# A change to a kernel

A Trainium2 kernel in Tile for eight cores. Each change is traced through the code before it is run; then its result is given, and at the end why.

## The inputs

From the reference program:

~~~python
kernel_name = 'mk_flamingo_gated_d1_seqx_r4_d9c9ec'
~~~

The reference program's inputs, by name, type and shape, before any split over the cores:

~~~text
x: bfloat16 [4, 512, 512]
ctx_1024: bfloat16 [4, 512, 256]
g_xattn: bfloat16 [1]
g_ffn: bfloat16 [1]
L0_xattn_Wq: bfloat16 [128, 256]
L0_xattn_bq: bfloat16 [128]
L0_xattn_Wk: bfloat16 [128, 256]
L0_xattn_bk: bfloat16 [128]
L0_ffn_Wr: bfloat16 [64, 512]
L0_ffn_router_bias: bfloat16 [64]
L0_ffn_affinity: bfloat16 [64, 4]
L0_ffn_te_W1: bfloat16 [256, 512]
L0_ffn_te_b1: bfloat16 [256]
L0_ffn_te_W2: bfloat16 [4, 256]
L0_ffn_te_b2: bfloat16 [4]
L0_ffn_Wg: bfloat16 [64, 512, 128]
L0_ffn_Wu: bfloat16 [64, 512, 128]
L0_ffn_Wd: bfloat16 [64, 128, 512]
L0_ffn_Sg: bfloat16 [2, 512, 512]
L0_ffn_Su: bfloat16 [2, 512, 512]
L0_ffn_Sd: bfloat16 [2, 512, 512]
~~~

## The kernel

This version passes the check below.

~~~python
import numpy as np
import concourse.bass as bass
from concourse import mybir
from concourse.libnrt import (
    PhysicalAddress,
    get_dma_mask_from_physical,
    logical_to_physical_core_id,
)
from concourse.kernels.custom_comms.operand import DstId, remote_transfer
from concourse.masks import make_identity
dt = mybir.dt
BF, FH, F32 = dt.bfloat16, dt.float16, dt.float32
ACT = mybir.ActivationFunctionType
ALU = mybir.AluOpType
AX = mybir.AxisListType
ENG = mybir.EngineType
NT = 4
P = 128
EL = 32
CAP = 24
NG = 8
GE = 4
NX = 4
XPOS = 8
LV = -(-P // CAP) - 1
EDGES = (0, 256, 384, 512)
NQ = len(EDGES) - 1
def input_shard_spec():
    b = ("core_a", "core_b")
    return {
        "x": (b, None, None),
        "ctx_1024": (b, None, None),
        "L0_ffn_Wg": ("hbm", None, None),
        "L0_ffn_Wu": ("hbm", None, None),
        "L0_ffn_Wd": ("hbm", None, None),
        "L0_ffn_Sg": ("hbm", None, None),
        "L0_ffn_Su": ("hbm", None, None),
        "L0_ffn_Sd": ("hbm", None, None),
    }
def kernel(tc, ins, outs):
    nc = tc.nc
    with (
        tc.sbuf_pool(name="keep", bufs=1) as keep,
        tc.psum_pool(name="ps", bufs=1) as ps,
        tc.manual_schedule(engines={ENG.PE, ENG.DVE, ENG.Activation}),
    ):
        body(tc, nc, ins, outs[0], keep, ps)
def body(tc, nc, ins, out, keep, ps):
    I = {k.replace("L0_xattn_", "").replace("L0_ffn_", ""): v for k, v in ins.items()}
    sync, act, pool, dve, pe = nc.sync, nc.scalar, nc.gpsimd, nc.vector, nc.tensor
    mid_cm = tc.sbuf_pool(name="mid", bufs=1)
    mid = mid_cm.__enter__()
    attn_cm = tc.sbuf_pool(name="attn", bufs=1)
    ap = attn_cm.__enter__()
    def PT(shape, dtype, tag):
        return ps.tile(shape, dtype, name=tag, tag=tag, bufs=4 if tag == "acc" else 2)
    def pbc(a, n=P):
        return a.partition_broadcast(n)
    def row(a):
        return a.rearrange("(o n) -> o n", o=1)
    idb = keep.tile([P, P], BF, name="idb")
    make_identity(nc, idb[:])
    idh = keep.tile([P, P], FH, name="idh")
    make_identity(nc, idh[:])
    ctx_sb = ap.tile([P, NT, 256], BF, name="ctx_sb")
    wq_sb = ap.tile([P, 256], BF, name="wq_sb")
    wk_sb = ap.tile([P, 256], BF, name="wk_sb")
    x_sb = ap.tile([P, NT, 512], BF, name="x_sb")
    act.dma_start(out=wq_sb[:], in_=I["Wq"][:, :])
    act.dma_start(out=wk_sb[:], in_=I["Wk"][:, :])
    for t in range(0, NT, 2):
        sync.dma_start(out=ctx_sb[:, t:t + 2], in_=I["ctx_1024"][0, t * P:t * P + 256, :].rearrange("(t p) c -> p t c", p=P))
    for t in range(0, NT, 2):
        sync.dma_start(out=x_sb[:, t:t + 2], in_=I["x"][0, t * P:t * P + 256, :].rearrange("(t p) c -> p t c", p=P))
    warm = keep.tile([P, 1], F32, name="warm")
    dve.memset(warm[:], 0.0)
    act.activation(out=warm[:], in_=warm[:], func=ACT.Exp)
    zero = ap.tile([P, 512], BF, name="zero")
    dve.memset(zero[:], 0.0)
    def keep_warm(n, tag="acc"):
        pz = PT([P, 512], F32, tag)
        for _ in range(n):
            pe.matmul(pz[:], lhsT=zero[:, :P], rhs=zero[:], start=True, stop=True)
    keep_warm(5)
    bqk = ap.tile([P, 2], BF, name="bqk")
    act.dma_start(out=bqk[:, 0:1], in_=I["bq"][:].rearrange("(p o) -> p o", o=1))
    act.dma_start(out=bqk[:, 1:2], in_=I["bk"][:].rearrange("(p o) -> p o", o=1))
    w1_sb = ap.tile([P, 2, 512], BF, name="w1_sb")
    w2_sb = ap.tile([4, 256], BF, name="w2_sb")
    b1_sb = ap.tile([1, 256], BF, name="b1_sb")
    b2_sb = ap.tile([1, 4], BF, name="b2_sb")
    g2 = keep.tile([P, 2], BF, name="g2")
    sync.dma_start(out=g2[:, 0:1], in_=pbc(I["g_xattn"][:]))
    sync.dma_start(out=g2[:, 1:2], in_=pbc(I["g_ffn"][:]))
    sync.dma_start(out=w1_sb[:], in_=I["te_W1"][:, :].rearrange("(c p) d -> p c d", p=P))
    sync.dma_start(out=w2_sb[:], in_=I["te_W2"][:, :])
    sync.dma_start(out=b1_sb[:], in_=row(I["te_b1"][:]))
    sync.dma_start(out=b2_sb[:], in_=row(I["te_b2"][:]))
    mhalf = keep.tile([P, NT], F32, name="mhalf")
    pool.memset(mhalf[:], -0.5)
    h = (pool.partition_id()) % 2
    wr_sb = ap.tile([64, 512], BF, name="wr_sb")
    rb_sb = ap.tile([P, 64], BF, name="rb_sb")
    af_sb = ap.tile([P, 64, 4], BF, name="af_sb")
    for i, off in ((0, h * 32), (1, 32 - h * 32)):
        pool.dma_start(out=wr_sb[i * 32:(i + 1) * 32, :], in_=I["Wr"][bass.ds(off, 32), :])
        pool.dma_start(out=rb_sb[:, i * 32:(i + 1) * 32], in_=pbc(I["router_bias"][bass.ds(off, 32)]))
        pool.dma_start(out=af_sb[:, i * 32:(i + 1) * 32, :], in_=pbc(I["affinity"][bass.ds(off, 32), :]))
    sg_sb = keep.tile([P, 4, 512], BF, name="sg_sb")
    su_sb = keep.tile([P, 4, 512], BF, name="su_sb")
    sd_sb = keep.tile([P, 4, 512], BF, name="sd_sb", tag="sd")
    sync.dma_start(out=sg_sb[:], in_=I["Sg"][0, :, :].rearrange("(p k) f -> p k f", k=4))
    sync.dma_start(out=su_sb[:], in_=I["Su"][0, :, :].rearrange("(p k) f -> p k f", k=4))
    wg_all = keep.tile([P, EL, 4, 128], BF, name="wg_all")
    wu_all = keep.tile([P, EL, 4, 128], BF, name="wu_all")
    wd_all = keep.tile([P, EL, 512], BF, name="wd_all")
    for g in range(NG):
        es = slice(g * GE, (g + 1) * GE)
        sync.dma_start(out=wg_all[:, es], in_=I["Wg"][es, :, :].rearrange("e (p k) f -> p e k f", k=4))
        sync.dma_start(out=wu_all[:, es], in_=I["Wu"][es, :, :].rearrange("e (p k) f -> p e k f", k=4))
        sync.dma_start(out=wd_all[:, es], in_=I["Wd"][es, :, :].rearrange("e f d -> f e d"))
        if g == 0:
            sync.dma_start(out=sd_sb[:], in_=I["Sd"][0, :, :].rearrange("(j p) d -> p j d", p=P))
    ups = keep.tile([P, P], FH, name="ups")
    pool.memset(ups[:], 1.0)
    pool.affine_select(out=ups[:], in_=ups[:], compare_op=ALU.is_gt, fill=0.0, base=0,
                       pattern=[[1, P]], channel_multiplier=-1)
    one1 = keep.tile([P, P], FH, name="one1")
    pool.memset(one1[:], 1.0)
    avg = keep.tile([P, 1], FH, name="avg")
    pool.memset(avg[:], 1.0 / 512)
    ctab = np.zeros((P, 32 + 32 + LV + NX + 40 + NX * EL), np.float32)
    ctab[:, :32] = np.where(np.arange(32) < CAP, np.arange(1, 33), -1.0)
    ctab[:, 32:64] = np.arange(32)
    ctab[:, 64:64 + LV] = CAP * np.arange(1, LV + 1)
    ctab[:, 64 + LV:64 + LV + NX] = np.arange(1, NX + 1)
    ctab[:, 64 + LV + NX:104 + LV + NX] = NX * np.arange(40)
    ctab[:, 104 + LV + NX:] = (np.arange(EL) * EL ** np.arange(NX)[:, None]).reshape(-1)
    iota_t = nc.inline_tensor(ctab)
    consts = keep.tile([P, ctab.shape[1]], F32, name="consts")
    pool.dma_start(out=consts[:], in_=iota_t[:, :])
    iota = consts[:, 0:32]
    eidx = consts[:, 32:64]
    lvls = consts[:, 64:64 + LV]
    xidx = consts[:, 64 + LV:64 + LV + NX]
    rnds = consts[:, 64 + LV + NX:104 + LV + NX]
    epack = consts[:, 104 + LV + NX:].rearrange("p (x e) -> p x e", x=NX)
    flat = keep.tile([P, NT, 512], FH, name="flat")
    flatT = keep.tile([P, 4, 512], FH, name="flatT", tag="fT")
    x1h = keep.tile([P, NT, 512], FH, name="x1h")
    tg = keep.tile([P, 2], F32, name="tg")
    wsel = keep.tile([P, NT, EL], F32, name="wsel")
    pos1 = keep.tile([P, NT, EL], F32, name="pos1")
    cumf = keep.tile([P, LV, EL], F32, name="cumf")
    rbase = keep.tile([P, 1], F32, name="rbase")
    nr_i = keep.tile([1, 1], dt.int32, name="nr_i")
    hsh = keep.tile([P, 4, 512], BF, name="hsh", tag="hsh")
    ctxT = ap.tile([P, 2, 512], BF, name="ctxT")
    wqT = ap.tile([P, 2, P], BF, name="wqT")
    wkT = ap.tile([P, 2, P], BF, name="wkT")
    qT = ap.tile([P, 512], F32, name="qT")
    kT = ap.tile([P, 512], F32, name="kT")
    bqkf = ap.tile([P, 2], F32, name="bqkf")
    pw = PT([P, 4, P], BF, "w")
    for c in range(2):
        pe.transpose(pw[:, c, :], wq_sb[:, c * P:(c + 1) * P], idb[:])
    for c in range(2):
        pe.transpose(pw[:, 2 + c, :], wk_sb[:, c * P:(c + 1) * P], idb[:])
    pcs = []
    for c in range(2):
        pc = PT([P, 4, P], BF, "gu")
        for t in range(NT):
            pe.transpose(pc[:, t, :], ctx_sb[:, t, c * P:(c + 1) * P], idb[:])
        pcs.append(pc)
    act.copy(out=wqT[:], in_=pw[:, 0:2, :])
    dve.tensor_copy(out=wkT[:], in_=pw[:, 2:4, :])
    act.copy(out=ctxT[:, 0, :], in_=pcs[0][:].rearrange("p t f -> p (t f)"))
    dve.tensor_copy(out=ctxT[:, 1, :], in_=pcs[1][:].rearrange("p t f -> p (t f)"))
    dve.tensor_copy(out=bqkf[:], in_=bqk[:])
    xln = ap.tile([P, NT, 512], FH, name="xln")
    mv = ap.tile([P, NT, 2], F32, name="mv")
    def ln1_stats(t):
        st = ap.tile([P, 6], F32, name=f"st{t}")
        dve.bn_stats(out=st[:], in_=x_sb[:, t, :])
        dve.bn_aggr(out=mv[:, t, :], in_=st[:])
    pq = PT([P, 512], F32, "w")
    pk = PT([P, 512], F32, "gu")
    for c in range(2):
        pe.matmul(pk[:], lhsT=wkT[:, c, :], rhs=ctxT[:, c, :], start=c == 0, stop=c == 1)
    for c in range(2):
        pe.matmul(pq[:], lhsT=wqT[:, c, :], rhs=ctxT[:, c, :], start=c == 0, stop=c == 1)
    ln1_stats(0)
    act.activation(out=kT[:, 256:], in_=pk[:, 256:], func=ACT.Identity, bias=bqkf[:, 1:2])
    dve.tensor_scalar(out=kT[:, :256], in0=pk[:, :256], scalar1=bqkf[:, 1:2], scalar2=None, op0=ALU.add)
    act.activation(out=qT[:, :256], in_=pq[:, :256], func=ACT.Identity, bias=bqkf[:, 0:1])
    dve.tensor_scalar(out=qT[:, 256:], in0=pq[:, 256:], scalar1=bqkf[:, 0:1], scalar2=None, op0=ALU.add)
    act.activation(out=tg[:], in_=g2[:], func=ACT.Tanh)
    en = []
    for m in range(NT):
        p_ = PT([P, 512], F32, "acc")
        pe.matmul(p_[:], lhsT=qT[:, m * P:(m + 1) * P], rhs=kT[:], start=True, stop=True)
        en.append(p_)
    rs1_ = ap.tile([P, NT], F32, name="rs1_")
    ve1 = ap.tile([P, NT], F32, name="ve1")
    def ln1_rstd(a, b):
        pool.tensor_scalar(out=ve1[:, a:b], in0=mv[:, a:b, 1], scalar1=1e-5, scalar2=None, op0=ALU.add)
        pool.tensor_tensor(out=rs1_[:, a:b], in0=ve1[:, a:b], in1=mhalf[:, a:b], op=ALU.pow)
    def ln1_apply(t):
        dve.tensor_scalar(out=xln[:, t, :], in0=x_sb[:, t, :], scalar1=mv[:, t, 0:1], scalar2=rs1_[:, t:t + 1],
                          op0=ALU.subtract, op1=ALU.mult)
    attT = ap.tile([P, 4, 512], FH, name="attT")
    xlnT = ap.tile([P, 4, 512], FH, name="xlnT")
    nm = ap.tile([P, NT], F32, name="nm")
    zs = ap.tile([P, NT], F32, name="zs")
    rz = ap.tile([P, NT], F32, name="rz")
    prs, p16s = [], []
    def soft_max(m):
        dve.tensor_reduce(out=nm[:, m:m + 1], in_=en[m][:], axis=AX.X, op=ALU.max, negate=True)
        pr = ap.tile([P, 512], F32, name="pr", tag="pr", bufs=2)
        act.activation(out=pr[:], in_=en[m][:], func=ACT.Exp, bias=nm[:, m:m + 1], accum_out=zs[:, m:m + 1])
        prs.append(pr)
    def soft_scale(m):
        dve.reciprocal(out=rz[:, m:m + 1], in_=zs[:, m:m + 1])
        p16 = ap.tile([P, 512], FH, name="p16", tag="p16", bufs=2)
        dve.tensor_scalar(out=p16[:], in0=prs[m][:], scalar1=rz[:, m:m + 1], scalar2=None, op0=ALU.mult)
        px = PT([P, 4, P], FH, "w")
        for n in range(4):
            pe.transpose(px[:, n, :], p16[:, n * P:(n + 1) * P], idh[:])
        (act.copy if m != 2 else dve.tensor_copy)(out=attT[:, :, m * P:(m + 1) * P], in_=px[:])
    wrT = ap.tile([P, 4, 64], BF, name="wrT")
    w2T = ap.tile([P, 2, 4], BF, name="w2T")
    w1T = ap.tile([P, 4, 2, P], BF, name="w1T")
    def tr_w1(c):
        pw = PT([P, 4, P], BF, "gu")
        for k in range(4):
            pe.transpose(pw[:, k, :], w1_sb[:, c, k::4], idb[:])
        return lambda: act.copy(out=w1T[:, :, c, :], in_=pw[:])
    def tr_wr():
        pw = PT([P, 4, 64], BF, "gu")
        for k in range(4):
            pe.transpose(pw[:, k, :], wr_sb[:, k::4], idb[:64, :64])
        act.copy(out=wrT[:], in_=pw[:])
        pw = PT([P, 2, 4], BF, "gu")
        for c in range(2):
            pe.transpose(pw[:, c, :], w2_sb[:, c * P:(c + 1) * P], idb[:4, :4])
        act.copy(out=w2T[:], in_=pw[:])
    def xln_tr(k, eng):
        px = PT([P, 4, P], FH, "gu")
        for t in range(NT):
            pe.transpose(px[:, t, :], xln[:, t, k * P:(k + 1) * P], idh[:])
        eng(out=xlnT[:, k, :], in_=px[:].rearrange("p t f -> p (t f)"))
    ev0 = tr_w1(0)
    ev1 = tr_w1(1)
    ln1_stats(1)
    ln1_rstd(0, 2)
    soft_max(0)
    soft_max(1)
    ev0()
    ln1_stats(2)
    soft_scale(0)
    soft_max(2)
    ev1()
    ln1_stats(3)
    ln1_rstd(2, 4)
    soft_scale(1)
    soft_max(3)
    ln1_apply(0)
    ln1_apply(1)
    soft_scale(2)
    ln1_apply(2)
    ln1_apply(3)
    soft_scale(3)
    xln_tr(0, dve.tensor_copy)
    xln_tr(1, act.copy)
    xln_tr(2, dve.tensor_copy)
    xln_tr(3, act.copy)
    tr_wr()
    xm = [PT([P, 512], F32, "acc") for _ in range(NT)]
    for t in range(NT):
        for n in range(4):
            pe.matmul(xm[t][:, :256], lhsT=xlnT[:, n, t * P:(t + 1) * P], rhs=attT[:, n, :256], start=n == 0, stop=n == 3)
    act.activation(out=warm[:], in_=warm[:], func=ACT.Gelu)
    x1 = ap.tile([P, NT, 512], F32, name="x1")
    sx = ap.tile([P, NT, 4], F32, name="sx")
    pmean = PT([P, 4], F32, "gu")
    for t in range(NT):
        for n in range(4):
            pe.matmul(xm[t][:, 256:], lhsT=xlnT[:, n, t * P:(t + 1) * P], rhs=attT[:, n, 256:], start=n == 0, stop=n == 3)
    def x1_sum(t):
        pm = xm[t]
        dve.scalar_tensor_tensor(out=x1[:, t, :], in0=pm[:], scalar=tg[:, 0:1], in1=x_sb[:, t, :],
                                 op0=ALU.mult, op1=ALU.add, accum_out=sx[:, t, 0:1])
        dve.tensor_scalar(out=sx[:, t, 1:2], in0=sx[:, t, 0:1], scalar1=-1.0 / 512, scalar2=None, op0=ALU.mult)
        sq = ap.tile([P, 512], F32, name="sq", tag="sq", bufs=1)
        act.activation(out=sq[:], in_=x1[:, t, :], func=ACT.Square, bias=sx[:, t, 1:2], accum_out=sx[:, t, 2:3])
        pool.tensor_scalar(out=sx[:, t, 2:3], in0=sx[:, t, 2:3], scalar1=1.0 / 512, scalar2=1e-5, op0=ALU.mult, op1=ALU.add)
        pool.tensor_tensor(out=sx[:, t, 3:4], in0=sx[:, t, 2:3], in1=mhalf[:, 0:1], op=ALU.pow)
    def x1_norm(t):
        dve.tensor_scalar(out=flat[:, t, :], in0=x1[:, t, :], scalar1=sx[:, t, 1:2], scalar2=sx[:, t, 3:4],
                          op0=ALU.add, op1=ALU.mult)
        for k in range(4):
            pe.matmul(pmean[:, k:k + 1], lhsT=flat[:, t, k::4], rhs=avg[:], start=t == 0 and k == 0,
                      stop=t == NT - 1 and k == 3, skip_group_check=True)
        px = PT([P, 4, P], FH, "w")
        for k in range(4):
            pe.transpose(px[:, k, :], flat[:, t, k::4], idh[:])
        return px
    def x1_tr(t, px):
        (act.copy if t < 3 else dve.tensor_copy)(out=flatT[:, :, t * P:(t + 1) * P], in_=px[:])
    dve.memset(pmean[:], 0.0)
    keep_warm(6, "gu")
    x1_sum(0)
    x1_sum(1)
    x1_sum(2)
    px0 = x1_norm(0)
    x1_sum(3)
    x1_tr(0, px0)
    px1 = x1_norm(1)
    x1_tr(1, px1)
    px2 = x1_norm(2)
    x1_tr(2, px2)
    px3 = x1_norm(3)
    meanT = ap.tile([P, 4], FH, name="meanT")
    dve.tensor_copy(out=meanT[:], in_=pmean[:])
    ph1 = PT([P, 2], F32, "gu")
    for c in range(2):
        for k in range(4):
            pe.matmul(ph1[:, c:c + 1], lhsT=w1T[:, k, c, :], rhs=meanT[:, k:k + 1], start=k == 0, stop=False)
        pe.matmul(ph1[:, c:c + 1], lhsT=b1_sb[0:1, c * P:(c + 1) * P], rhs=one1[0:1, 0:1], start=False, stop=True)
    h1 = ap.tile([P, 2], FH, name="h1")
    act.activation(out=h1[:], in_=ph1[:], func=ACT.Gelu)
    x1_tr(3, px3)
    afh = ap.tile([P, 64, 4], F32, name="afh")
    pool.tensor_scalar(out=afh[:], in0=af_sb[:], scalar1=0.5, scalar2=None, op0=ALU.mult)
    plg = PT([P, NT, 64], F32, "acc")
    for t in range(NT):
        for k in range(4):
            pe.matmul(plg[:, t, :], lhsT=flatT[:, k, t * P:(t + 1) * P], rhs=wrT[:, k, :], start=k == 0, stop=k == 3)
    ptl = PT([P, 4], F32, "gu")
    for c in range(2):
        pe.matmul(ptl[:], lhsT=h1[:, c:c + 1].to_broadcast([P, P]), rhs=w2T[:, c, :], start=c == 0, stop=False)
    pe.matmul(ptl[:], lhsT=one1[0:1, :], rhs=b2_sb[0:1, :], start=False, stop=True)
    sh_ps = {}
    def shared_mm(j, which, tag):
        w_ = (sg_sb, su_sb)[which]
        p_ = PT([P, 512], F32, tag)
        for k in range(4):
            pe.matmul(p_[:], lhsT=w_[:, k, j * P:(j + 1) * P], rhs=flatT[:, k, :], start=k == 0, stop=k == 3)
        sh_ps[j, which] = p_
    def shared_act(j):
        sl = mid.tile([P, 512], F32, name="sls", tag="sls", bufs=1)
        act.activation(out=sl[:], in_=sh_ps[j, 0][:], func=ACT.Silu)
        dve.scalar_tensor_tensor(out=hsh[:, j, :], in0=sl[:], scalar=tg[:, 1:2], in1=sh_ps[j, 1][:],
                                 op0=ALU.mult, op1=ALU.mult)
    shared_mm(0, 0, "acc")
    shared_mm(0, 1, "acc")
    tnm = ap.tile([P, 1], F32, name="tnm")
    dve.tensor_reduce(out=tnm[:], in_=ptl[:], axis=AX.X, op=ALU.max, negate=True)
    te = ap.tile([P, 4], F32, name="te")
    tz = ap.tile([P, 1], F32, name="tz")
    act.activation(out=te[:], in_=ptl[:], func=ACT.Exp, bias=tnm[:], accum_out=tz[:])
    for t in range(NT):
        act.mul(out=x1h[:, t, :], in_=x1[:, t, :], mul=0.5)
    rbf = mid.tile([P, 64], F32, name="rbf")
    pool.tensor_copy(out=rbf[:], in_=rb_sb[:])
    dom = mid.tile([P, 64], F32, name="dom")
    domt = mid.tile([P, 64, 4], F32, name="domt")
    dve.tensor_tensor(out=domt[:], in0=afh[:], in1=te[:].unsqueeze(1).broadcast_to([P, 64, 4]), op=ALU.mult)
    trz = mid.tile([P, 1], F32, name="trz")
    dve.reciprocal(out=trz[:], in_=tz[:])
    dve.tensor_reduce(out=dom[:], in_=domt[:], axis=AX.X, op=ALU.add)
    domb = ap.tile([P, 64], F32, name="domb")
    dve.scalar_tensor_tensor(out=domb[:], in0=dom[:], scalar=trz[:], in1=rb_sb[:], op0=ALU.mult, op1=ALU.add)
    se = mid.tile([P, NT, 64], F32, name="se")
    dve.tensor_tensor(out=se[:], in0=plg[:], in1=domb[:].unsqueeze(1).broadcast_to([P, NT, 64]), op=ALU.add)
    lg = mid.tile([P, NT, 64], F32, name="lg")
    pool.tensor_tensor(out=lg[:], in0=se[:], in1=rbf[:].unsqueeze(1).broadcast_to([P, NT, 64]), op=ALU.subtract)
    t8 = mid.tile([P, NT, 8], F32, name="t8")
    for t in range(NT):
        dve.max(out=t8[:, t, :], in_=se[:, t, :])
    mloc = mid.tile([P, NT, EL], FH, name="mloc")
    dve.tensor_tensor(out=mloc[:], in0=se[:, :, :EL], in1=t8[:, :, 3:4].broadcast_to([P, NT, EL]), op=ALU.is_ge)
    ppos = PT([P, NT, EL], F32, "gu")
    pe.matmul(ppos[:], lhsT=ups[:], rhs=mloc[:], start=True, stop=True)
    lmx = mid.tile([P, NT], F32, name="lmx")
    dve.tensor_reduce(out=lmx[:], in_=lg[:], axis=AX.X, op=ALU.max, negate=True)
    mk = mid.tile([P, NT, 64], FH, name="mk")
    dve.tensor_tensor(out=mk[:], in0=se[:], in1=t8[:, :, 3:4].broadcast_to([P, NT, 64]), op=ALU.is_ge)
    dve.scalar_tensor_tensor(out=pos1[:], in0=ppos[:], scalar=1.0, in1=mloc[:], op0=ALU.add, op1=ALU.mult)
    def make_sel(pos, eng):
        s = keep.tile([P, GE, NT, 32], FH, name="sel", tag="sel", bufs=3)
        eng.tensor_tensor(
            out=s[:],
            in0=pos.rearrange("p t e -> p e t").unsqueeze(3).broadcast_to([P, GE, NT, 32]),
            in1=iota.unsqueeze(1).unsqueeze(1).broadcast_to([P, GE, NT, 32]),
            op=ALU.is_equal)
        return s
    sel0 = make_sel(pos1[:, :, 0:GE], dve)
    pcnt = PT([P, NT, EL], F32, "gu")
    pe.matmul(pcnt[:], lhsT=one1[:], rhs=mloc[:], start=True, stop=True)
    shared_mm(1, 0, "acc")
    ee = mid.tile([P, NT, 64], F32, name="ee")
    s2 = mid.tile([P, NT], F32, name="s2")
    em = mid.tile([P, NT, 64], F32, name="em")
    s1 = mid.tile([P, NT], F32, name="s1")
    rs1 = mid.tile([P, NT], F32, name="rs1")
    ce = mid.tile([P, EL], F32, name="ce")
    def w_logits():
        for t in range(NT):
            act.activation(out=ee[:, t, :], in_=lg[:, t, :], func=ACT.Exp, bias=lmx[:, t:t + 1],
                           accum_out=s2[:, t:t + 1])
        pool.tensor_tensor(out=em[:], in0=ee[:], in1=mk[:], op=ALU.mult)
    def w_weights():
        dve.tensor_reduce(out=s1[:], in_=em[:], axis=AX.X, op=ALU.add)
        dve.scalar_tensor_tensor(out=s1[:], in0=s2[:], scalar=1e-8, in1=s1[:], op0=ALU.mult, op1=ALU.add)
        dve.reciprocal(out=rs1[:], in_=s1[:])
        dve.tensor_scalar(out=rs1[:], in0=rs1[:], scalar1=tg[:, 1:2], scalar2=None, op0=ALU.mult)
        pool.tensor_tensor(out=wsel[:], in0=em[:, :, :EL], in1=rs1[:].unsqueeze(2).broadcast_to([P, NT, EL]), op=ALU.mult)
    def x_count():
        dve.tensor_reduce(out=ce[:], in_=pcnt[:].rearrange("p t e -> p e t"), axis=AX.X, op=ALU.max)
    def x_list():
        fl = mid.tile([P, LV, EL], F32, name="fl")
        dve.tensor_tensor(out=fl[:], in0=ce[:].unsqueeze(1).broadcast_to([P, LV, EL]),
                          in1=lvls.unsqueeze(2).broadcast_to([P, LV, EL]), op=ALU.is_gt)
        cu = mid.tile([P, LV, EL], F32, name="cu")
        f2 = fl[:].rearrange("p j e -> p (j e)")
        dve.tensor_tensor_scan(out=cu[:].rearrange("p j e -> p (j e)"), data0=f2, data1=f2, initial=0.0,
                               op0=ALU.add, op1=ALU.max)
        pool.tensor_tensor(out=cumf[:], in0=cu[:], in1=fl[:], op=ALU.mult)
        nrf = mid.tile([P, 40], F32, name="nrf")
        dve.tensor_scalar(out=nrf[:], in0=rnds, scalar1=cu[:, LV - 1, EL - 1:EL], scalar2=None, op0=ALU.is_lt)
        nrs = mid.tile([1, 1], F32, name="nrs")
        dve.tensor_reduce(out=nrs[:], in_=nrf[0:1, :], axis=AX.X, op=ALU.add)
        dve.tensor_copy(out=nr_i[:], in_=nrs[:])
        pool.memset(rbase[:], 0.0)
    attn_cm.__exit__(None, None, None)
    with tc.sbuf_pool(name="moe", bufs=1) as mp:
        rx = [mp.tile([P, 7, NT, EDGES[q + 1] - EDGES[q]], BF, name=f"rx{q}") for q in range(NQ)]
        packs = {}
        def packed(kind, n):
            shape, dtype = ([GE, NT, 32], BF) if kind == "hb" else ([GE, P], FH)
            if n == "f" or n >= 6:
                if kind not in packs:
                    tag = "hsh" if kind == "hb" else "sd"
                    packs[kind] = keep.tile([P, 4] + shape, dtype, name=f"{kind}p", tag=tag)
                    if kind == "hb":
                        pool.memset(packs[kind][:, :, :, :, CAP:], 0.0)
                return packs[kind][:, 3 if n == 'f' else n - 6]
            t_ = (mid if n < 2 else mp).tile([P] + shape, dtype, name=f"{kind}{n}")
            if kind == "hb":
                pool.memset(t_[:, :, :, CAP:], 0.0)
            return t_[:]
        def shared_down(t):
            pe.matmul(acc[t][:], lhsT=idh[:], rhs=x1h[:, t, :], start=True, stop=False, skip_group_check=True)
            for j in range(4):
                pe.matmul(acc[t][:], lhsT=hsh[:, j, t * P:(t + 1) * P], rhs=sd_sb[:, j, :],
                          start=False, stop=False, skip_group_check=True)
        class Group:
            def __init__(self, n, pos, wts, weights, sel=None, eng=None):
                self.hb = packed("hb", n)
                self.ST = packed("ST", n)
                self.weights = weights
                self.wts = wts
                self.sel = sel if sel is not None else make_sel(pos, eng or dve)
                self.XT = mid.tile([P, 4, GE, NT, CAP], FH, name="XT", tag="XT", bufs=2)
            def gather(self, k):
                px = PT([P, GE, NT, CAP], F32, "w")
                for t in range(NT):
                    pe.matmul(px[:, :, t, :], lhsT=flat[:, t, k::4], rhs=self.sel[:, :, t, :CAP],
                              start=True, stop=True)
                (dve.tensor_copy if k > 1 else act.copy)(
                    out=self.XT[:, k].rearrange("p e t s -> p (e t s)"), in_=px[:].rearrange("p e t s -> p (e t s)"))
            def gu_start(self):
                self.pgu = [PT([P, GE, NT * CAP], F32, "gu") for _ in range(2)]
            def gu_mm(self, q, e):
                w_ = self.weights(e)[q]
                for k in range(4):
                    pe.matmul(self.pgu[q][:, e], lhsT=w_[:, k, :],
                              rhs=self.XT[:, k, e].rearrange("p t s -> p (t s)"), start=k == 0, stop=k == 3)
            def gu_silu(self):
                self.sl = mid.tile([P, GE, NT * CAP], F32, name="sl", tag="sl", bufs=1)
                act.activation(out=self.sl[:], in_=self.pgu[0][:], func=ACT.Silu)
            def gu_mul(self):
                dve.tensor_tensor(out=self.hb[:, :, :, :CAP],
                                  in0=self.sl[:].rearrange("p e (t s) -> p e t s", t=NT),
                                  in1=self.pgu[1][:].rearrange("p e (t s) -> p e t s", t=NT), op=ALU.mult)
            def y_start(self, lo, hi):
                self.lo, self.hi, self.w = lo, hi, hi - lo
                self.Y = mp.tile([P, GE, self.w], BF, name="Y", tag="Y", bufs=6)
            def y(self, e0, tag="w", eng=0):
                n = 512 // self.w
                py = PT([P, n, self.w], F32, tag)
                for i in range(n):
                    pe.matmul(py[:, i], lhsT=self.hb[:, e0 + i].rearrange("p t s -> p (t s)"),
                              rhs=self.weights(e0 + i)[2][:, self.lo:self.hi], start=True, stop=True)
                (act.copy if eng else dve.tensor_copy)(out=self.Y[:, e0:e0 + n, :], in_=py[:])
            def make_selw(self):
                self.selw = mid.tile([P, GE, NT, 32], FH, name="selw", tag="selw", bufs=2)
                self.selw_inst = pool.tensor_tensor(
                    out=self.selw[:], in0=self.sel[:],
                    in1=self.wts.rearrange("p t e -> p e t").unsqueeze(3).broadcast_to([P, GE, NT, 32]),
                    op=ALU.mult)
            def st(self):
                pst = PT([P, GE, P], FH, "w")
                for e in range(GE):
                    pe.transpose(pst[:, e, :], self.selw[:, e].rearrange("p t s -> p (t s)"), idh[:])
                act.copy(out=self.ST, in_=pst[:])
            def combine(self, lo, hi, last=False):
                for e in range(GE):
                    for t in range(NT):
                        r = slice(t * 32, t * 32 + 32)
                        pe.matmul(acc[t][:, lo:hi], lhsT=self.ST[r, e, :], rhs=self.Y[r, e, lo - self.lo:hi - self.lo],
                                  start=False, stop=last and e == GE - 1,
                                  tile_position=(t * 32, 0), skip_group_check=True)
        def base_group(g, sel=None, eng=None):
            es = slice(g * GE, g * GE + GE)
            return Group(g, pos1[:, :, es], wsel[:, :, es],
                         lambda e: (wg_all[:, g * GE + e], wu_all[:, g * GE + e], wd_all[:, g * GE + e, :]), sel, eng)
        def extra_list():
            cr = mp.tile([P, LV, EL], F32, name="cr")
            pool.tensor_scalar(out=cr[:], in0=cumf[:], scalar1=rbase[:], scalar2=None, op0=ALU.subtract)
            oh = mp.tile([P, NX, LV, EL], FH, name="oh")
            dve.tensor_tensor(out=oh[:], in0=cr[:].unsqueeze(1).broadcast_to([P, NX, LV, EL]),
                              in1=xidx.unsqueeze(2).unsqueeze(3).broadcast_to([P, NX, LV, EL]), op=ALU.is_equal)
            ohe = mp.tile([P, NX, EL], F32, name="ohe")
            dve.tensor_reduce(out=ohe[:], in_=oh[:].rearrange("p x j e -> p x e j"), axis=AX.X, op=ALU.add)
            pool.tensor_tensor(out=oh[:], in0=oh[:],
                               in1=lvls.unsqueeze(1).unsqueeze(3).broadcast_to([P, NX, LV, EL]), op=ALU.mult)
            bx = mp.tile([P, NX], F32, name="bx")
            tmp = mp.tile([P, NX, EL], F32, name="tmpe")
            pool.tensor_tensor(out=tmp[:], in0=ohe[:], in1=epack, op=ALU.mult)
            big = mp.tile([P, NT, NX, EL], FH, name="big")
            bigw = mp.tile([P, NT, NX, EL], FH, name="bigw")
            for t in range(NT):
                pool.tensor_tensor(out=big[:, t], in0=ohe[:], in1=pos1[:, t].unsqueeze(1).broadcast_to([P, NX, EL]), op=ALU.mult)
                pool.tensor_tensor(out=bigw[:, t], in0=ohe[:], in1=wsel[:, t].unsqueeze(1).broadcast_to([P, NX, EL]), op=ALU.mult)
            pool.tensor_scalar(out=rbase[:], in0=rbase[:], scalar1=float(NX), scalar2=None, op0=ALU.add)
            return oh, bx, tmp, big, bigw
        def extra_weights(lst, at):
            oh, bx, tmp, big, bigw = lst
            ex = mp.tile([1, 1], dt.int32, name="ex")
            exf = mp.tile([1, 1], F32, name="exf")
            dve.tensor_reduce(out=exf[:], in_=tmp[0:1].rearrange("p x e -> p (x e)"), axis=AX.X, op=ALU.add)
            dve.tensor_copy(out=ex[:], in_=exf[:])
            ids = nc.values_load(ex[0:1, 0:1], engines=[ENG.SP], min_val=0, max_val=EL ** NX - 1)
            xg, xu, xd = [(wg_all, wu_all)[w_][:, j * GE:(j + 1) * GE] for w_, j in ((0, at), (1, at), (0, at + 2))]
            xd = xd.rearrange("p e k f -> p e (k f)")
            for i in range(NX):
                d = bass.ds((ids // EL ** i) % EL, 1)
                sync.dma_start(out=xg[:, i:i + 1], in_=I["Wg"][d, :, :].rearrange("e (p k) f -> p e k f", k=4))
                sync.dma_start(out=xu[:, i:i + 1], in_=I["Wu"][d, :, :].rearrange("e (p k) f -> p e k f", k=4))
                sync.dma_start(out=xd[:, i:i + 1], in_=I["Wd"][d, :, :].rearrange("e f d -> f e d"))
            return lambda e: (xg[:, e], xu[:, e], xd[:, e])
        def extra_slots(lst):
            oh, bx, tmp, big, bigw = lst
            dve.tensor_reduce(out=bx[:], in_=oh[:].rearrange("p x j e -> p x (j e)"), axis=AX.X, op=ALU.add)
            px_ = mp.tile([P, NT, NX], F32, name="posx")
            wx_ = mp.tile([P, NT, NX], F32, name="wx")
            dve.tensor_reduce(out=px_[:], in_=big[:], axis=AX.X, op=ALU.add)
            dve.tensor_reduce(out=wx_[:], in_=bigw[:], axis=AX.X, op=ALU.add)
            dve.tensor_tensor(out=px_[:], in0=px_[:], in1=bx[:].unsqueeze(1).broadcast_to([P, NT, NX]), op=ALU.subtract)
            return px_[:], wx_[:]
        def extra_group(n, slots, weights):
            return Group(n, *slots, weights)
        def steps(g, nxt, prv, ahead=None, st=None):
            if prv is not None:
                prv.y_start(0, EDGES[1])
            def nxt_gather(k):
                if nxt is not None:
                    nxt.gather(k)
            g.gu_start()
            g.gu_mm(0, 0)
            nxt_gather(0)
            g.gu_mm(0, 1)
            nxt_gather(1)
            g.gu_mm(0, 2)
            if prv is not None:
                prv.y(0, eng=0)
            g.gu_mm(0, 3)
            g.gu_silu()
            nxt_gather(2)
            if ahead is not None:
                ahead()
            g.gu_mm(1, 0)
            if prv is not None:
                prv.y(2, eng=1)
            g.gu_mm(1, 1)
            nxt_gather(3)
            g.gu_mm(1, 2)
            if st is not None:
                st.st()
            g.gu_mm(1, 3)
            g.gu_mul()
        order = list(range(XPOS)) + ["x"] + list(range(XPOS, NG))
        groups = [base_group(0, sel0)]
        w_logits()
        groups[0].gather(0)
        groups[0].gather(1)
        x_count()
        groups[0].gather(2)
        groups[0].gather(3)
        act.activation(out=warm[:], in_=warm[:], func=ACT.Silu)
        shared_mm(1, 1, "acc")
        done = []
        clear = [(q, r) for q in range(NQ) for r in range(7)]
        groups.append(base_group(1))
        def make_next(n):
            def make():
                if n + 2 <= NG:
                    o = order[n + 2]
                    groups.append(extra_group(NG, slots, xw) if o == "x" else base_group(o))
            return make
        for n in range(NG + 1):
            nxt = groups[n + 1] if n + 1 <= NG else None
            prv = groups[n - 1] if n else None
            late = groups[n] if n > 5 else prv
            if n:
                late.make_selw()
            if n == 5:
                groups[5].make_selw()
            steps(groups[n], nxt, prv, make_next(n), st=late)
            if n == 0:
                w_weights()
            if n == 5:
                groups[5].st()
            if 1 <= n <= 4:
                shared_act(n - 1)
            if n in (2, 3):
                for which in range(2):
                    shared_mm(n, which, "acc")
            if n == 1:
                x_list()
            if n == 2:
                lst = extra_list()
            if n == 4:
                xw = extra_weights(lst, 0)
            if n == 5:
                slots = extra_slots(lst)
                acc = [PT([P, 512], F32, "acc") for _ in range(NT)]
                for t in range(NT):
                    shared_down(t)
                nr = nc.values_load(nr_i[0:1, 0:1], min_val=0, max_val=40)
            if n == NG - 1:
                tc.mark_branch_hint_location("more", hint="LikelyTaken")
            if n > 3:
                with tc.issue_after(late.selw_inst.ins):
                    for q, r in clear[:6]:
                        pool.memset(rx[q][:, r], 0.0)
                clear = clear[6:]
            if n:
                done.append(prv)
            if n > 4:
                for d in done[:2]:
                    d.combine(0, EDGES[1])
                done = done[2:]
        assert not clear
        last = groups[-1]
        last.y_start(0, EDGES[1])
        last.y(0, "w", 0)
        last.y(2, "w", 1)
        with tc.If(nr > 1, preferred_fallthrough_block=True, label="more"):
            with tc.For_i(1, nr):
                fallback(extra_list, extra_weights, extra_slots, extra_group, steps)
        pball = keep.tile([P, NT * 512], BF, name="pball", tag="fT")
        pb = [pball[:, NT * EDGES[q]:NT * EDGES[q + 1]].rearrange("p (t d) -> p t d", t=NT) for q in range(NQ)]
        def evac_piece(q, both=True):
            lo, hi = EDGES[q], EDGES[q + 1]
            for t in range(NT):
                (act.copy if t % 2 or not both else dve.tensor_copy)(out=pb[q][:, t, :], in_=acc[t][:, lo:hi])
        def send_piece(cc, q):
            for arm in tc.SwitchCoreId([ENG.Pool], n=256):
                rank = arm.logical % 8
                first = arm.logical - rank
                def phys(lg_):
                    return logical_to_physical_core_id(lg_ % 128, arm.node_id_4, trn_type="TRN2")
                root = phys(first)
                pa = PhysicalAddress.from_phys(root)
                if rank:
                    cc.remote_dma_fused([remote_transfer(
                        dst_ids=[DstId(rid=pa.rid, pnc=pa.pnc)],
                        dma_engine_mask=get_dma_mask_from_physical(arm.pa.phys, root),
                        remote_sem=cc.sems[q].sem,
                        src=pb[q].rearrange("p t d -> p (t d)"),
                        dst=rx[q][:, rank - 1].rearrange("p t d -> p (t d)"))])
                else:
                    n = sum(bin(get_dma_mask_from_physical(phys(first + r), root)).count("1") for r in range(1, 8))
                    cc.wait_entry_barrier(synchronizes=[rx[q][:]])
                    cc.wait_inc(cc.sems[q], n, acquire=[rx[q][:]])
                    if q == 0:
                        for b in (2, 3):
                            sum_first(pool, b)
        def sum_first(eng, b):
            a0 = pb[0] if b == 0 else rx[0][:, 2 * b - 1]
            eng.tensor_tensor(out=rx[0][:, 2 * b], in0=a0, in1=rx[0][:, 2 * b], op=ALU.add)
        def finish_first():
            for b in range(4):
                if b < 2:
                    sum_first(dve, b)
                dst = rx[0][:, 2 * b]
                sync.dma_start(out=out[b, :, :EDGES[1]].rearrange("(t p) d -> p t d", p=P), in_=dst)
        def finish_rest():
            dsts = [pb[0]] + [rx[0][:, 2 * b - 1] for b in range(1, 4)]
            for q in range(1, NQ):
                lo, hi = EDGES[q] - EDGES[1], EDGES[q + 1] - EDGES[1]
                for b in range(4):
                    a0 = pb[q] if b == 0 else rx[q][:, 2 * b - 1]
                    dve.tensor_tensor(out=dsts[b][:, :, lo:hi], in0=a0, in1=rx[q][:, 2 * b], op=ALU.add)
                    if q == NQ - 1:
                        (sync, act)[b % 2].dma_start(out=out[b, :, EDGES[1]:].rearrange("(t p) d -> p t d", p=P), in_=dsts[b])
        def y_rest(gs):
            for i, g in enumerate(gs):
                g.y_start(EDGES[1], 512)
                for j in range(2):
                    g.y(2 * j, ("w", "gu")[i % 2], j)
        done.append(last)
        with tc.collective(replica_groups=[list(range(8))], shared_outs=[r[:] for r in rx], sems=NQ) as cc:
            y_rest(groups[:2])
            for d in done:
                d.combine(0, EDGES[1], last=d is last)
            evac_piece(0)
            send_piece(cc, 0)
            y_rest(groups[2:5])
            for g in groups[:5]:
                g.combine(EDGES[1], 512)
            y_rest(groups[5:7])
            y_rest(groups[7:])
            finish_first()
            for q in range(1, NQ):
                for g in groups[5:]:
                    g.combine(EDGES[q], EDGES[q + 1], last=g is last)
                evac_piece(q)
                send_piece(cc, q)
            finish_rest()
    mid_cm.__exit__(None, None, None)
def fallback(extra_list, extra_weights, extra_slots, extra_group, steps):
    lst = extra_list()
    xw = extra_weights(lst, 1)
    xg = extra_group("f", extra_slots(lst), xw)
    for k in range(4):
        xg.gather(k)
    steps(xg, None, None)
    xg.make_selw()
    xg.st()
    for lo, hi in ((0, 256), (256, 512)):
        xg.y_start(lo, hi)
        for e0 in (0, 2):
            xg.y(e0)
        xg.combine(lo, hi)
~~~

## The check

Each version is built for the chip and then run in the instruction-level simulator with its race detector on. The run must end, and the outputs must be finite and agree with the reference within bounds. A version can fail by a data race, a semaphore race, a deadlock, NaN or inf, wrong values, a read of memory that it has not written, or a refusal by the build. The simulator fills memory that was never written with NaN and refuses most reads of bytes that still belong to an earlier tile. Tile gives a tile its slot at its first write; tiles of one tag take their slots in the order in which the code first writes them, while other ready work may be reordered; a deadlock over slots is found when the kernel is built.

## Change 1, to the kernel above

~~~diff
--- before.py
+++ after.py
@@ -676,12 +676,15 @@
                 root = phys(first)
                 pa = PhysicalAddress.from_phys(root)
                 if rank:
+                    mask = get_dma_mask_from_physical(arm.pa.phys, root)
                     cc.remote_dma_fused([remote_transfer(
                         dst_ids=[DstId(rid=pa.rid, pnc=pa.pnc)],
-                        dma_engine_mask=get_dma_mask_from_physical(arm.pa.phys, root),
+                        dma_engine_mask=mask,
                         remote_sem=cc.sems[q].sem,
                         src=pb[q].rearrange("p t d -> p (t d)"),
-                        dst=rx[q][:, rank - 1].rearrange("p t d -> p (t d)"))])
+                        dst=rx[q][:, rank - 1].rearrange("p t d -> p (t d)"))], local_sem=cc.sems[NQ])
+                    cc.wait_inc(cc.sems[NQ], bin(mask).count("1"), acquire_for_writing=[pb[q]],
+                                block_collective=q == NQ - 1)
                 else:
                     n = sum(bin(get_dma_mask_from_physical(phys(first + r), root)).count("1") for r in range(1, 8))
                     cc.wait_entry_barrier(synchronizes=[rx[q][:]])
@@ -693,11 +696,11 @@
             a0 = pb[0] if b == 0 else rx[0][:, 2 * b - 1]
             eng.tensor_tensor(out=rx[0][:, 2 * b], in0=a0, in1=rx[0][:, 2 * b], op=ALU.add)
         def finish_first():
-            for b in range(4):
-                if b < 2:
-                    sum_first(dve, b)
-                dst = rx[0][:, 2 * b]
-                sync.dma_start(out=out[b, :, :EDGES[1]].rearrange("(t p) d -> p t d", p=P), in_=dst)
+            for b in range(2):
+                sum_first(dve, b)
+            for arm in tc.SwitchCoreId([ENG.SP], n=256):
+                for b in range(4 if arm.logical % 8 == 0 else 0):
+                    sync.dma_start(out=out[b, :, :EDGES[1]].rearrange("(t p) d -> p t d", p=P), in_=rx[0][:, 2 * b])
         def finish_rest():
             dsts = [pb[0]] + [rx[0][:, 2 * b - 1] for b in range(1, 4)]
             for q in range(1, NQ):
@@ -713,7 +716,7 @@
                 for j in range(2):
                     g.y(2 * j, ("w", "gu")[i % 2], j)
         done.append(last)
-        with tc.collective(replica_groups=[list(range(8))], shared_outs=[r[:] for r in rx], sems=NQ) as cc:
+        with tc.collective(replica_groups=[list(range(8))], shared_outs=[r[:] for r in rx], sems=NQ + 1) as cc:
             y_rest(groups[:2])
             for d in done:
                 d.combine(0, EDGES[1], last=d is last)
~~~

### Trace

1. The hunks, in order.
 - Hunk 1 (`send_piece`, rank other than 0): names `mask`, adds `local_sem=cc.sems[NQ]` to the remote DMA and adds a Pool `cc.wait_inc` of `bin(mask).count("1")` on `cc.sems[NQ]`, with `acquire_for_writing=[pb[q]]` and `block_collective=q == NQ - 1`.
 - Hunk 2 (`finish_first`): both DVE sums come first; the four stores from `rx[0][:, 0]`, `2`, `4`, `6` move into a SP `SwitchCoreId`, and only a core with `logical % 8 == 0` issues them.
 - Hunk 3: `sems=NQ` becomes `NQ + 1`. No tile, PSUM bank, pool tag or shape changes.

2. Semaphore indices. `EDGES = (0, 256, 384, 512)`, so NQ = 3. The remote semaphores are `cc.sems[0]`, `[1]`, `[2]`; the new one is `cc.sems[3]`. With `sems=NQ + 1` there are four, so index 3 exists. Rank 0 takes the else arm and never touches its own `sems[3]`; a non-root never waits on its own `sems[0..2]`. Remote and local counts therefore do not meet in one semaphore. This closes on `sems=NQ + 1`.

3. Amounts. The root waits on `sems[q]` for the sum over r = 1..7 of the popcount of `get_dma_mask_from_physical(phys(first + r), root)`. That fixes one increment per engine in a sender's mask on the remote side. The new wait expects the popcount of that same sender's mask, `get_dma_mask_from_physical(arm.pa.phys, root)`, on the local side. Could the local side count 16 instead? The Trainium skill says that a DMA's increment counts participating engines, with 16 reached on an ordinary DMA because the issuer fills in the rest; it does not say what a fused remote DMA posts locally. The printed remote count supports one per engine. No line contradicts it.

4. One semaphore for three sends: can send 1's increments meet wait 0? The skill warns that two DMAs in flight sharing a semaphore let a wait pass early. On rank 3, say, with popcount m: q=0 issues its DMA on Pool and then waits for m; q=1 is a later `SwitchCoreId` unit on the same Pool queue; q=2 is another. Conditional blocks are scheduled as discrete units, so the wait of q=0 stands between the DMA of q=0 and the DMA of q=1. Only one send is in flight at a time, and m is the whole count of that send, so no partial fill from a later one is possible. Whether the waits use values m, 2m, 3m or consume the count is inside `wait_inc`, whose name counts increments; either reading is satisfied. The race closes on the wait following the DMA inside the same arm.

5. What does the new wait protect? `finish_rest` has `dsts = [pb[0]] + ...`, and DVE writes `pb[0][:, :, 0:128]` at q=1 and `128:256` at q=2. On a non-root the remote DMA of q=0 reads `pb[0]`. The new `acquire_for_writing=[pb[0]]` puts completion of that read ahead of the DVE overwrite. `pb[1]` and `pb[2]` are only read afterwards.

6. Can the added wait hang? A sender's Pool now waits for its own transfer before it may issue the next. The transfer needs its destination in the root's `rx[q]`, and the root's arm runs `cc.wait_entry_barrier(synchronizes=[rx[q][:]])` followed by a wait for seven senders. Root Pool at q=0 waits for all seven q=0 sends; each of those needs that sender's `evac_piece(0)`, issued before. At q=1 the root waits for q=1 sends, which need q=0 sends complete, and those already completed before the root passed q=0. The local wait needs no later action by the root. At q=2 the same holds. No cycle forms.

7. Other Pool work behind the wait. After `send_piece(cc, 0)` the remaining Pool items are the later sends; selections and memsets precede the collective. PE, DVE and Activation proceed with `combine` and `evac_piece(1)`, which write `pb[1]`, disjoint columns of `pball` from 0:1024 read by q=0 (`pb[1]` is 1024:1536). Even if tracking were by the whole tile, DVE would wait for a send that completes by itself.

8. `block_collective` is False for q = 0, 1 and True for q = 2. Could the collective close with a local increment outstanding? Pool reaches q=2's wait only after the waits of 0 and 1, so the last wait covers all three. The flag's inner behaviour is not shown; the Pool order makes the last one sufficient.

9. `finish_first` producers. Stores for b = 0, 1 read `rx[0][:, 0]` and `rx[0][:, 2]`, written by `sum_first(dve, b)` just above. Stores for b = 2, 3 read `rx[0][:, 4]` and `[:, 6]`, written by `sum_first(pool, b)` in rank 0's arm of `send_piece(cc, 0)`, traced earlier. The cross-engine waits are Tile's. Does the SP arm lose the Pool dependency because the write lies in another switch's arm? The previous version's plain SP store read those slots after the Pool switch, and the tile history is the same; the new reader lies in an arm whose core is the one that executed the writer. Both DVE sums being ahead of store 0 only delays it.

10. Later writers of what the SP stores read. `finish_rest` writes `pb[0]` and `rx[0][:, 1]`, `3`, `5`; stores read slots 0, 2, 4, 6. They are disjoint. DVE reading `pb[q]` and `rx[q]` for q > 0 touches other tiles. No write-after-read hazard arises. No Pool or DVE instruction waits for SP in a way that SP waits for back.

11. Legality. SP is a DMA-issuing queue and `dma_start` from SBUF to DRAM is its ordinary work; the shapes `out[b, :, :256]` and `rx[0][:, 2 * b]` are as they were. Arms with `range(0)` are empty; `SwitchCoreId` already takes an engine list, and SP is a sequencer able to branch. `cc.sems[NQ]` is passed without `.sem` to `local_sem`, while `remote_sem=cc.sems[q].sem` carries it; `wait_inc` accepts the wrapper form, so a builder-level call can want the wrapper for its tracking. The signature is not printed, and this remains an open build risk.

12. Outputs on cores 1..7. Their `out[b, :, 0:256]` is now never written. Is it checked? In the version that passes, a non-root has no `wait_inc` for incoming data and receives none: its `rx` holds the memset zeros, so it stored zeros for b = 1..3 and half a sum for b = 0. Those are wrong values, yet that version passes, so the non-root copies are not compared. The root's copy is complete: ranks 1..7 land in slots 0..6, and all four b are stored in both column halves. If the output were one shared buffer, the seven cores' zero stores would have raced with the root's. An unwritten, uncompared copy is not read by any instruction.

13. Weighing. No certain fault is found. The riskiest new access is the reuse of `cc.sems[3]` by three sends, closed by the full-count wait in the same Pool arm before the next send. Next come the unwritten non-root columns, closed by the evidence that those copies were already meaningless, and the unprinted signature of `local_sem`. The forecast is a pass, with residual risk in the builder's handling of the new arguments and of the SP switch.

Verdict before the run: it passes the check (chance of passing: 69 in 100).

### Result

The version failed with a semaphore race.

~~~text
concourse.bass_interp.WorkerRaceCondition: Worker process crashed during simulation: 3 (exit code 1)
Worker 3 raised bass_rust.SemaphoreRace: DVE (I-12649) waits for semaphore $104 collective_3_88 >= 16, which can be met by Pool (I-1906) (incremented it to 16) and also by Pool (I-2823) (incremented it to 32): on hardware the wait may pass after either.
~~~

## Trying a fix

On worker 3 a DVE wait for semaphore $104 to reach 16 can be met by Pool I-1906, which brings it to 16, or by I-2823, which brings it to 32. The printed reader of such a count is DVE's later write of `pb[0]` in `finish_rest`, held by `acquire_for_writing=[pb[q]]`. Step 4 took `cc.wait_inc` for a stop on Pool. By default it only declares a count, so on worker 3 for q = 0 nothing holds send 1 until send 0 has finished. Both feed `cc.sems[NQ]`; the increments of send 1 follow neither the DVE wait nor those that it counted. The line that set this off is `local_sem=cc.sems[NQ]`. The three sends need separate counts. A semaphore for each q gives that, q = 1 and 2 included.

~~~diff
--- before.py
+++ after.py
@@ -683,6 +683,6 @@
                         remote_sem=cc.sems[q].sem,
                         src=pb[q].rearrange("p t d -> p (t d)"),
-                        dst=rx[q][:, rank - 1].rearrange("p t d -> p (t d)"))], local_sem=cc.sems[NQ])
-                    cc.wait_inc(cc.sems[NQ], bin(mask).count("1"), acquire_for_writing=[pb[q]],
+                        dst=rx[q][:, rank - 1].rearrange("p t d -> p (t d)"))], local_sem=cc.sems[NQ + q])
+                    cc.wait_inc(cc.sems[NQ + q], bin(mask).count("1"), acquire_for_writing=[pb[q]],
                                 block_collective=q == NQ - 1)
                 else:
@@ -717,5 +717,5 @@
                     g.y(2 * j, ("w", "gu")[i % 2], j)
         done.append(last)
-        with tc.collective(replica_groups=[list(range(8))], shared_outs=[r[:] for r in rx], sems=NQ + 1) as cc:
+        with tc.collective(replica_groups=[list(range(8))], shared_outs=[r[:] for r in rx], sems=2 * NQ) as cc:
             y_rest(groups[:2])
             for d in done:
~~~

With `sems=2 * NQ` the slots are 0 to 5: 0 to 2 count arrivals at the root, 3 to 5 each count one local send. The DVE wait for `pb[0]` is then on slot 3, which no later send touches. Two more slots are taken. What remains is whether the local count equals the mask's popcount, and whether the SP switch or the unwritten `out` columns on cores 1 to 7 hide a second fault. A pass is likely. Chance of passing: 82 in 100.

The patched version passed the check.

The pass bears out the shared slot as the fault, and the patch, which was not run on a chip, cures it. "The three sends need separate counts" is too strong: a blocking wait between sends would also order them. The message concerns the first count, which the printed code ties to `pb[0]`; that slots 4 and 5 must differ was not tested alone. It takes two more slots.

## Why change 1 failed

For DMA increments such as these, a wait for at least a count is safe against an uncounted increment only if that increment is ordered after the wait or after the counted ones; this is a settled rule of the detector. Before the change the sends had no `local_sem=`, and each piece had its own remote `cc.sems[q]`. On a chip, by the Trainium skill's DMA page, two DMAs sharing a semaphore can release DVE while `pb[0]` is still being read.

The trace in hindsight. Step 4 went wrong. It raised the right question and cited the right warning, then closed it with "Only one send is in flight at a time". The hunk itself spoke against that: `block_collective=q == NQ - 1` is False for q=0 and q=1, and an argument selecting a blocking form implies that the other form does not block. `acquire_for_writing=[pb[q]]` points to the real waiter, the later writer of `pb[0]`, which step 5 found to be DVE.

Step 6 ("Pool now waits for its own transfer before it may issue the next") and step 8 ("Pool reaches q=2's wait only after the waits of 0 and 1") rest on the same error. So do step 1's "Pool `cc.wait_inc`" for q=0 and q=1, step 7's Pool work "behind the wait" and step 13's "full-count wait in the same Pool arm". In the patched version the blocking wait of q=2 covers its own slot alone; the counts of q=0 and q=1 are waited for at the latest when the kernel ends.

Step 6 also has root Pool waiting for the sends: at q=0 that is true only through Pool's own `sum_first` reads of acquired `rx[0]`, and for q=1 and q=2 the reads in `finish_rest`, on DVE, wait. Step 2 is wrong that rank 0 never touches `sems[3]` and that a non-root never waits on `sems[0..2]`: an instruction after the switch waits for the largest count over the arms, and the join pads the other arms up to it. Its conclusion that remote and local counts stay in separate semaphores holds. Step 12's unwritten non-root columns and step 11's `local_sem=cc.sems[...]` form stand in the patched version too, which passed.

To carry over. When several sends in a collective share one local semaphore, find which instruction really executes each `cc.wait_inc`: without `block_collective=True` it holds no engine, so a later send can add to the semaphore that an acquired buffer's writer waits on. Give each send its own semaphore, or order the later send after that writer's wait or after the earlier send's increments.
